# First raw-Bass version of the whole ViT block: patch embedding, CoPE attention, two layer norms and shared-plus-routed FFN, software-pipelined over groups of three images

A Trainium2 kernel in raw Bass, reviewed for correctness before it was run.

## The reference

~~~python
import numpy as np
import jax
import jax.numpy as jnp
def _softmax(x, axis=-1):
    return jax.nn.softmax(x, axis=axis)
def _gelu(x):
    return jax.nn.gelu(x, approximate=True)
def _silu(x):
    return jax.nn.silu(x)
def _sigmoid(x):
    return jax.nn.sigmoid(x)
def _layernorm(x, axis=-1, eps=1e-05):
    m = jnp.mean(x, axis=axis, keepdims=True)
    v = jnp.var(x, axis=axis, keepdims=True)
    return (x - m) / jnp.sqrt(v + eps)
def _scatter_add(tgt, idx, src, axis=0):
    return tgt.at[idx].add(src)
def _segment_sum(src, seg, n):
    return jax.ops.segment_sum(src, seg, n)
kernel_name = 'mk_vit_tower_postln_d1_tok_img1024_r4_00a3bc'
def setup_inputs(seed: int=0):
    np.random.seed(seed)
    _w = jnp.asarray
    def _rec_inputs():
        import jax
        import jax.numpy as jnp
        _rk = jax.random.key(seed)
        x = -0.00016672 + 0.999947 * jax.random.normal(jax.random.fold_in(_rk, 1), (64, 3, 96, 96), jnp.float32)
        return x
    x = _rec_inputs()
    def _L0_tok_setup():
        import jax, jax.numpy as jnp
        import numpy as np
        IMG = 96
        PATCH = 16
        C_IN = 3
        EMBED = 256
        NPH = IMG // PATCH
        NUM_PATCHES = NPH * NPH
        PATCH_DIM = PATCH * PATCH * C_IN
        key = jax.random.key(seed)
        k_x, k_w, k_b, k_cls, k_pos = jax.random.split(key, 5)
        x = jax.random.normal(k_x, (64, C_IN, IMG, IMG), dtype=jnp.float32)
        W = jax.random.normal(k_w, (EMBED, PATCH_DIM), dtype=jnp.float32) * (1.0 / np.sqrt(PATCH_DIM))
        b = jax.random.normal(k_b, (EMBED,), dtype=jnp.float32) * 0.01
        cls_token = jax.random.normal(k_cls, (1, 1, EMBED), dtype=jnp.float32) * 0.02
        pos_embed = jax.random.normal(k_pos, (1, NUM_PATCHES + 1, EMBED), dtype=jnp.float32) * 0.02
        return {'x': x, 'W': W, 'b': b, 'cls_token': cls_token, 'pos_embed': pos_embed}
    _L0_tok_all = _L0_tok_setup()
    _L0_tok_in = {k: v for k, v in _L0_tok_all.items() if k in ('W', 'b', 'cls_token', 'pos_embed')}
    del _L0_tok_all
    def _L0_attn_setup():
        import jax, jax.numpy as jnp
        import numpy as np
        HEADS = 16
        DIM_HEAD = 64
        T_MAX = DIM_HEAD
        def _cope(q, sim, pos_emb):
            G = jax.nn.sigmoid(sim)
            P = jnp.flip(jnp.cumsum(jnp.flip(G, axis=-1), axis=-1), axis=-1)
            P = jnp.minimum(P, T_MAX - 1)
            P_floor = jnp.floor(P)
            P_ceil_i = jnp.ceil(P).astype(jnp.int32)
            P_floor_i = P_floor.astype(jnp.int32)
            E = jnp.einsum('bnc,ct->bnt', q, pos_emb)
            E_ceil = jnp.take_along_axis(E, P_ceil_i, axis=-1)
            E_floor = jnp.take_along_axis(E, P_floor_i, axis=-1)
            w = P - P_floor
            return w * E_ceil + (1.0 - w) * E_floor
        key = jax.random.key(seed)
        ks = jax.random.split(key, 6)
        B, N, D = (1, 512, 256)
        inner = HEADS * DIM_HEAD
        return {'x': jax.random.normal(ks[0], (B, N, D), dtype=jnp.float32), 'Wq': jax.random.normal(ks[1], (D, inner), dtype=jnp.float32) * 0.02, 'Wkv': jax.random.normal(ks[2], (D, 2 * inner), dtype=jnp.float32) * 0.02, 'Wout': jax.random.normal(ks[3], (inner, D), dtype=jnp.float32) * 0.02, 'b_out': jnp.zeros((D,), dtype=jnp.float32), 'pos_emb': jax.random.normal(ks[4], (DIM_HEAD, T_MAX), dtype=jnp.float32) * 0.02}
    _L0_attn_all = _L0_attn_setup()
    _L0_attn_in = {k: v for k, v in _L0_attn_all.items() if k in ('Wq', 'Wkv', 'Wout', 'b_out', 'pos_emb')}
    del _L0_attn_all
    def _L0_ffn_setup():
        import jax, jax.numpy as jnp
        import numpy as np
        TOP_K = 2
        key = jax.random.key(seed)
        ks = jax.random.split(key, 8)
        B, S, H, F, E = (1, 256, 256, 256, 8)
        Fs = 2 * F
        s = lambda k, shape, scale: jax.random.normal(k, shape, dtype=jnp.float32) * scale
        return {'x': s(ks[0], (B, S, H), 1.0), 'router_w': s(ks[1], (H, E), 0.02), 'gate_w': s(ks[2], (E, H, F), 0.02), 'up_w': s(ks[3], (E, H, F), 0.02), 'down_w': s(ks[4], (E, F, H), 0.02), 'shared_gate_w': s(ks[5], (H, Fs), 0.02), 'shared_up_w': s(ks[6], (H, Fs), 0.02), 'shared_down_w': s(ks[7], (Fs, H), 0.02)}
    _L0_ffn_all = _L0_ffn_setup()
    _L0_ffn_in = {k: v for k, v in _L0_ffn_all.items() if k in ('router_w', 'gate_w', 'up_w', 'down_w', 'shared_gate_w', 'shared_up_w', 'shared_down_w')}
    del _L0_ffn_all
    return {'x': x, 'L0_tok_W': _L0_tok_in['W'], 'L0_tok_b': _L0_tok_in['b'], 'L0_tok_cls_token': _L0_tok_in['cls_token'], 'L0_tok_pos_embed': _L0_tok_in['pos_embed'], 'L0_attn_Wq': _L0_attn_in['Wq'], 'L0_attn_Wkv': _L0_attn_in['Wkv'], 'L0_attn_Wout': _L0_attn_in['Wout'], 'L0_attn_b_out': _L0_attn_in['b_out'], 'L0_attn_pos_emb': _L0_attn_in['pos_emb'], 'L0_ffn_router_w': _L0_ffn_in['router_w'], 'L0_ffn_gate_w': _L0_ffn_in['gate_w'], 'L0_ffn_up_w': _L0_ffn_in['up_w'], 'L0_ffn_down_w': _L0_ffn_in['down_w'], 'L0_ffn_shared_gate_w': _L0_ffn_in['shared_gate_w'], 'L0_ffn_shared_up_w': _L0_ffn_in['shared_up_w'], 'L0_ffn_shared_down_w': _L0_ffn_in['shared_down_w']}
def reference(x, L0_tok_W, L0_tok_b, L0_tok_cls_token, L0_tok_pos_embed, L0_attn_Wq, L0_attn_Wkv, L0_attn_Wout, L0_attn_b_out, L0_attn_pos_emb, L0_ffn_router_w, L0_ffn_gate_w, L0_ffn_up_w, L0_ffn_down_w, L0_ffn_shared_gate_w, L0_ffn_shared_up_w, L0_ffn_shared_down_w):
    import jax
    import jax.numpy as jnp
    def _L0_tok_ref(x, W, b, cls_token, pos_embed):
        import jax, jax.numpy as jnp
        import numpy as np
        IMG = 96
        PATCH = 16
        C_IN = 3
        EMBED = 256
        NPH = IMG // PATCH
        NUM_PATCHES = NPH * NPH
        PATCH_DIM = PATCH * PATCH * C_IN
        B, C, H, Wd = x.shape
        nph, npw = (H // PATCH, Wd // PATCH)
        patches = x.reshape(B, C, nph, PATCH, npw, PATCH)
        patches = patches.transpose(0, 2, 4, 1, 3, 5)
        patches = patches.reshape(B, nph * npw, C * PATCH * PATCH)
        proj = jnp.einsum('bnd,ed->bne', patches, W) + b
        cls = jnp.broadcast_to(cls_token, (B, 1, cls_token.shape[-1]))
        out = jnp.concatenate([cls, proj], axis=1) + pos_embed
        return out
    def _L0_attn_ref(x, Wq, Wkv, Wout, b_out, pos_emb):
        import jax, jax.numpy as jnp
        import numpy as np
        HEADS = 16
        DIM_HEAD = 64
        T_MAX = DIM_HEAD
        def _cope(q, sim, pos_emb):
            G = jax.nn.sigmoid(sim)
            P = jnp.flip(jnp.cumsum(jnp.flip(G, axis=-1), axis=-1), axis=-1)
            P = jnp.minimum(P, T_MAX - 1)
            P_floor = jnp.floor(P)
            P_ceil_i = jnp.ceil(P).astype(jnp.int32)
            P_floor_i = P_floor.astype(jnp.int32)
            E = jnp.einsum('bnc,ct->bnt', q, pos_emb)
            E_ceil = jnp.take_along_axis(E, P_ceil_i, axis=-1)
            E_floor = jnp.take_along_axis(E, P_floor_i, axis=-1)
            w = P - P_floor
            return w * E_ceil + (1.0 - w) * E_floor
        B, N, D = x.shape
        h, d = (HEADS, DIM_HEAD)
        scale = d ** (-0.5)
        q = x @ Wq
        kv = x @ Wkv
        k, v = jnp.split(kv, 2, axis=-1)
        def to_heads(t):
            return t.reshape(B, N, h, d).transpose(0, 2, 1, 3).reshape(B * h, N, d)
        q, k, v = (to_heads(q), to_heads(k), to_heads(v))
        sim = jnp.einsum('bid,bjd->bij', q, k) * scale
        sim = sim + _cope(q, sim, pos_emb)
        attn = jax.nn.softmax(sim, axis=-1)
        out = jnp.einsum('bij,bjd->bid', attn, v)
        out = out.reshape(B, h, N, d).transpose(0, 2, 1, 3).reshape(B, N, h * d)
        return out @ Wout + b_out
    def _L0_ffn_ref(x, router_w, gate_w, up_w, down_w, shared_gate_w, shared_up_w, shared_down_w):
        import jax, jax.numpy as jnp
        import numpy as np
        TOP_K = 2
        B, S, H = x.shape
        N = B * S
        xf = x.reshape(N, H)
        scores = jax.nn.softmax(xf @ router_w, axis=-1)
        topk_scores, topk_idx = jax.lax.top_k(scores, TOP_K)
        E = scores.shape[-1]
        combine = jnp.zeros((N, E), dtype=x.dtype).at[jnp.arange(N)[:, None], topk_idx].add(topk_scores)
        g = jnp.einsum('nh,ehf->enf', xf, gate_w)
        u = jnp.einsum('nh,ehf->enf', xf, up_w)
        y = jnp.einsum('enf,efh->enh', jax.nn.silu(g) * u, down_w)
        routed = jnp.einsum('enh,ne->nh', y, combine)
        shared = jax.nn.silu(xf @ shared_gate_w) * (xf @ shared_up_w) @ shared_down_w
        return (shared + routed).reshape(B, S, H)
    h = _L0_tok_ref(x, L0_tok_W, L0_tok_b, L0_tok_cls_token, L0_tok_pos_embed)
    h = _layernorm(h + _L0_attn_ref(h, L0_attn_Wq, L0_attn_Wkv, L0_attn_Wout, L0_attn_b_out, L0_attn_pos_emb), axis=-1)
    h = _layernorm(h + _L0_ffn_ref(h, L0_ffn_router_w, L0_ffn_gate_w, L0_ffn_up_w, L0_ffn_down_w, L0_ffn_shared_gate_w, L0_ffn_shared_up_w, L0_ffn_shared_down_w), axis=-1)
    return h
_drawn_inputs = setup_inputs
def setup_inputs(seed=0):
    import zlib
    import numpy as np
    out = dict(_drawn_inputs(seed))
    spreads = {'L0_attn_b_out': (0.0, 0.1)}
    factors = {'L0_tok_b': 5.267,
     'L0_attn_Wq': 8.0,
     'L0_attn_pos_emb': 8.0,
     'L0_ffn_router_w': 8.0,
     'L0_ffn_gate_w': 8.0,
     'L0_ffn_up_w': 8.0,
     'L0_ffn_down_w': 8.0,
     'L0_ffn_shared_gate_w': 8.0,
     'L0_ffn_shared_up_w': 8.0,
     'L0_ffn_shared_down_w': 8.0}
    for name, (base, spread) in spreads.items():
        noise = np.random.default_rng([zlib.crc32(name.encode()), seed]).standard_normal(out[name].shape)
        drawn = base * np.exp(spread * noise) if base else spread * noise
        out[name] = jnp.asarray(drawn.astype(out[name].dtype))
    for name, factor in factors.items():
        out[name] = (out[name] * factor).astype(out[name].dtype)
    return out
~~~

## The kernel

A first version; none has passed the check yet.

The kernel runs the full tower on 22 groups of three images (111 token rows), with all weights resident in SBUF and every semaphore written by hand. Attention for group t overlaps the FFN of group t-1, and the vector engine's CoPE steps are spread between the expert chunks. The CoPE gather becomes a barrel shift of a reversed position table in PSUM, driven by the bits of the ceiling of a reverse scan, followed by linear interpolation. The last group starts at image 61 so that it is full, and only image 63 is stored from it.

~~~python
from contextlib import ExitStack
import concourse.bass as bass
from concourse import mybir
ALU = mybir.AluOpType
ACT = mybir.ActivationFunctionType
F32 = mybir.dt.float32
I16 = mybir.dt.int16
U32 = mybir.dt.uint32
AX_X = mybir.AxisListType.X
def vit_tower(nc, x, tok_w, tok_b, cls_token, pos_embed, wq, wkv, wout, b_out, cope_emb,
              router_w, gate_w, up_w, down_w, sh_gate_w, sh_up_w, sh_down_w, out):
    P = 128
    IMGS, CH, SIDE, _ = x.shape
    EMB, PD = tok_w.shape
    TOK = pos_embed.shape[1]
    PATCH = 16
    NPH = SIDE // PATCH
    KE = EMB // P
    KP = PD // P
    INNER = wq.shape[1]
    DH = cope_emb.shape[0]
    HEADS = INNER // DH
    FT = INNER // P
    NEXP, _, FF = gate_w.shape
    SH = sh_gate_w.shape[1] // FF
    NFF = SH + NEXP
    TPG = 3
    ROWS = TPG * TOK
    G = -(-IMGS // TPG)
    XR = TPG * CH * NPH
    NPAT = TPG * NPH * NPH
    SL = TOK + 2
    HB = HEADS // 2
    SCALE = float(DH) ** -0.5
    RNE = 12582912.0
    EPS = 1e-5
    SHIFTS = [32, 16, 8, 4, 2]
    assert TOK + 1 < 64 and FF == 256 and EMB == 256 and ROWS <= P
    with ExitStack() as ctx:
        def sb(name, shape, dt=F32):
            return ctx.enter_context(nc.sbuf_tensor(name, shape, dt))
        def sem(name):
            return ctx.enter_context(nc.semaphore(name))
        tokT = sb("tokT", [P, KP, EMB])
        wq_sb = sb("wq_sb", [P, KE, INNER])
        wkv_sb = sb("wkv_sb", [P, KE, 2 * INNER])
        wout_sb = sb("wout_sb", [P, FT, EMB])
        gu_sb = sb("gu_sb", [P, NEXP, KE, 2, FF])
        down_sb = sb("down_sb", [P, NEXP, KE, EMB])
        sgu_sb = sb("sgu_sb", [P, SH, KE, 2, FF])
        sdown_sb = sb("sdown_sb", [P, SH * KE, EMB])
        rw_sb = sb("rw_sb", [P, KE, NEXP])
        bout_b = sb("bout_b", [P, EMB])
        pe_nat = sb("pe_nat", [TOK + 2, EMB])
        posT = sb("posT", [P, KE, TOK + 2])
        cope_nat = sb("cope_nat", [P, DH])
        ident = sb("ident", [P, P])
        same_img = sb("same_img", [P, TPG, TOK])
        cope_bd = sb("cope_bd", [P, 2, SL])
        posb = sb("posb", [P, KE, TOK])
        scan_keep = sb("scan_keep", [P, HEADS, SL])
        iota8 = sb("iota8", [P, NEXP])
        neg_half = sb("neg_half", [P, 1])
        x_sb = sb("x_sb", [XR, PATCH * SIDE])
        xp_sb = sb("xp_sb", [XR, NPH, PATCH * PATCH])
        patT = sb("patT", [P, 2, NPH, XR])
        hT = sb("hT", [P, KE, TPG, TOK])
        htok = sb("htok", [P, EMB])
        qD = sb("qD", [P, FT, TPG, ROWS])
        qT = sb("qT", [P, FT, TPG, TOK])
        kBD = sb("kBD", [P, FT, TPG, 2, TOK])
        v_sb = sb("v_sb", [P, INNER])
        th = sb("th", [P, HEADS, TOK])
        simS = sb("simS", [P, HEADS, TOK])
        gate = sb("gate", [P, HEADS, SL])
        u = sb("u", [P, HEADS, SL])
        rr = sb("rr", [P, HEADS, SL])
        dI = sb("dI", [P, HEADS, SL], I16)
        dE = sb("dE", [P, HEADS, SL], I16)
        bit = sb("bit", [P, len(SHIFTS), HEADS, SL], I16)
        q = rr
        qpos = sb("qpos", [P, HEADS, TOK], I16)
        nb = sb("nb", [P, HEADS, TOK])
        lg = sb("lg", [P, HEADS, TOK])
        attn = sb("attn", [P, HEADS, TPG, TOK])
        mx = sb("mx", [P, HEADS])
        w_nat = attn[:].rearrange("p h b j -> p (h b j)")[:, :KE * PD].rearrange("p (t d) -> p t d", t=KE)
        den = sb("den", [P, HEADS])
        rden = sb("rden", [P, HEADS])
        attnT = sb("attnT", [P, HEADS, ROWS])
        up = attnT[:].rearrange("p h r -> p (h r)")[:, :HEADS * SL].rearrange("p (h a) -> p h a", a=SL)
        o_sb = sb("o_sb", [P, INNER])
        oT = sb("oT", [P, FT, ROWS])
        res1 = sb("res1", [P, EMB])
        h1 = sb("h1", [P, EMB])
        h1T = sb("h1T", [P, KE, ROWS])
        st1 = sb("st1", [P, 6])
        mv1 = sb("mv1", [P, 2])
        ve1 = sb("ve1", [P, 1])
        rs1 = sb("rs1", [P, 1])
        st2 = sb("st2", [P, 6])
        mv2 = sb("mv2", [P, 2])
        ve2 = sb("ve2", [P, 1])
        rs2 = sb("rs2", [P, 1])
        rmax = sb("rmax", [P, 1])
        rlg = sb("rlg", [P, NEXP])
        rexp = sb("rexp", [P, NEXP])
        rsum = sb("rsum", [P, 1])
        rinv = sb("rinv", [P, 1])
        rsc = sb("rsc", [P, NEXP])
        top = sb("top", [P, 8])
        topi = sb("topi", [P, 8], U32)
        topf = sb("topf", [P, 8])
        c1 = sb("c1", [P, NEXP])
        c2 = sb("c2", [P, NEXP])
        comb = sb("comb", [P, NEXP])
        thg = sb("thg", [P, 2, FF])
        sg = sb("sg", [P, 2, FF])
        hid = sb("hid", [P, 2, FF])
        hidT = sb("hidT", [P, 2, KE, ROWS])
        res2 = sb("res2", [P, EMB])
        out_sb = sb("out_sb", [P, EMB])
        ps_g = ctx.enter_context(nc.psum_tensor("ps_g", [P, 2, 512], F32))
        ps_t = ctx.enter_context(nc.psum_tensor("ps_t", [P, 2, 512], F32))
        ps_e = ctx.enter_context(nc.psum_tensor("ps_e", [P, 2, 512], F32))
        ps_s = ctx.enter_context(nc.psum_tensor("ps_s", [P, 512], F32))
        ps_acc = ctx.enter_context(nc.psum_tensor("ps_acc", [P, 512], F32))
        w_tok = sem("w_tok")
        w_q = sem("w_q")
        w_kv = sem("w_kv")
        w_o = sem("w_o")
        w_ffn = sem("w_ffn")
        w_small = sem("w_small")
        zeroed = sem("zeroed")
        consts = sem("consts")
        setup_t = sem("setup_t")
        setup_sb = sem("setup_sb")
        tables = sem("tables")
        x_in = sem("x_in")
        xp_ready = sem("xp_ready")
        qT_ready = sem("qT_ready")
        xt_done = sem("xt_done")
        xt_sb = sem("xt_sb")
        emb_done = sem("emb_done")
        hT_ready = sem("hT_ready")
        qk_done = sem("qk_done")
        qk_sb = sem("qk_sb")
        sim_done = sem("sim_done")
        tanh_sb = sem("tanh_sb")
        sim_sb = sem("sim_sb")
        cope_done = sem("cope_done")
        v_done = sem("v_done")
        v_ready = sem("v_ready")
        ht_done = sem("ht_done")
        ht_sb = sem("ht_sb")
        htok_ready = sem("htok_ready")
        logits = sem("logits")
        attn_ready = sem("attn_ready")
        at_done = sem("at_done")
        at_sb = sem("at_sb")
        o_done = sem("o_done")
        o_ready = sem("o_ready")
        ot_done = sem("ot_done")
        ot_sb = sem("ot_sb")
        proj_done = sem("proj_done")
        res1_done = sem("res1_done")
        var1 = sem("var1")
        rstd1 = sem("rstd1")
        h1_ready = sem("h1_ready")
        h1t_done = sem("h1t_done")
        h1t_sb = sem("h1t_sb")
        rout_done = sem("rout_done")
        rlg_ready = sem("rlg_ready")
        rexp_ready = sem("rexp_ready")
        gu_done = sem("gu_done")
        thg_ready = sem("thg_ready")
        hid_ready = sem("hid_ready")
        hidt_done = sem("hidt_done")
        hidt_sb = sem("hidt_sb")
        ffn_done = sem("ffn_done")
        res2_done = sem("res2_done")
        var2 = sem("var2")
        rstd2 = sem("rstd2")
        out_ready = sem("out_ready")
        stored = sem("stored")
        dve_attn = sem("dve_attn")
        dve_ffn = sem("dve_ffn")
        DVE_ATTN = 26
        DVE_FFN = 21
        def first(g):
            return isinstance(g, int) and g == 0
        x_rows = x.rearrange("b c (r i) w -> (b c r) (i w)", i=PATCH)
        out_rows = out.rearrange("b t e -> (b t) e")
        def apart(eng):
            eng.nop(nofuse=True)
        def diagonal(ap):
            dims = list(ap.ap)
            step, n = dims[-2]
            return bass.AP(ap.tensor, ap.offset, dims[:-2] + [[step + TOK, n], [dims[-1][0], TOK]])
        block = ctx.enter_context(nc.Block())
        @block.sync
        def _(sp):
            def load_x(g, row):
                if not first(g):
                    sp.wait_ge(xp_ready, g)
                sp.dma_start(x_sb[:, :], x_rows[bass.ds(row, XR), :]).then_inc(x_in, 16)
            def store(g, row, lo, hi):
                sp.wait_ge(out_ready, g + 1)
                n = (hi - lo) // 16 * 16
                sp.dma_start(out_rows[bass.ds(row, n), :], out_sb[lo:lo + n, :]).then_inc(stored, 16)
                sp.dma_start(out_rows[bass.ds(row + n, hi - lo - n), :], out_sb[lo + n:hi, :]).then_inc(stored, 16)
            sp.dma_start(w_nat[:, :, :], tok_w.rearrange("(t p) d -> p t d", p=P)).then_inc(w_tok, 16)
            load_x(0, 0)
            sp.dma_start(pe_nat[:TOK, :], pos_embed[0]).then_inc(w_small, 16)
            sp.dma_start(pe_nat[TOK:TOK + 1, :], tok_b.rearrange("(a e) -> a e", a=1)).then_inc(w_small, 16)
            sp.dma_start(pe_nat[TOK + 1:, :], cls_token[0]).then_inc(w_small, 16)
            for h in range(2):
                sp.dma_start(cope_nat[DH * h:DH * h + DH, :], cope_emb).then_inc(w_small, 16)
            sp.dma_start(wq_sb[:, :, :], wq.rearrange("(t p) n -> p t n", p=P)).then_inc(w_q, 16)
            sp.dma_start(wkv_sb[:, :, :], wkv.rearrange("(t p) n -> p t n", p=P)).then_inc(w_kv, 16)
            sp.dma_start(wout_sb[:, :, :], wout.rearrange("(t p) n -> p t n", p=P)).then_inc(w_o, 16)
            sp.dma_start(bout_b[:, :], b_out.partition_broadcast(P)).then_inc(w_o, 16)
            sp.dma_start(rw_sb[:, :, :], router_w.rearrange("(t p) e -> p t e", p=P)).then_inc(w_ffn, 16)
            for t in range(KE):
                rows = slice(P * t, P * t + P)
                for j, w in enumerate((sh_gate_w, sh_up_w)):
                    sp.dma_start(sgu_sb[:, :, t, j, :], w[rows, :].rearrange("p (s f) -> p s f", f=FF)
                                 ).then_inc(w_ffn, 16)
                for j, w in enumerate((gate_w, up_w)):
                    sp.dma_start(gu_sb[:, :, t, j, :], w[:, rows, :].rearrange("e p f -> p e f")
                                 ).then_inc(w_ffn, 16)
                sp.dma_start(down_sb[:, :, t, :], down_w[:, rows, :].rearrange("e p n -> p e n")
                             ).then_inc(w_ffn, 16)
            sp.dma_start(sdown_sb[:, :, :], sh_down_w.rearrange("(t p) n -> p t n", p=P)).then_inc(w_ffn, 16)
            load_x(1, XR)
            with sp.Fori(2, G - 1) as t:
                load_x(t, t * XR)
                store(t - 2, (t - 2) * ROWS, 0, ROWS)
            load_x(G - 1, (IMGS - TPG) * CH * NPH)
            store(G - 3, (G - 3) * ROWS, 0, ROWS)
            store(G - 2, (G - 2) * ROWS, 0, ROWS)
            done = (G - 1) * TPG
            store(G - 1, done * TOK, (done - IMGS + TPG) * TOK, ROWS)
            sp.wait_ge(stored, 32 * G)
        N_W_FFN = 16 * (2 + 5 * KE)
        @block.gpsimd
        def _(pool):
            for buf in (qD, kBD, cope_bd, gate):
                nc.gpsimd.memset(buf[:], 0.0).then_inc(zeroed, 1)
            nc.gpsimd.memset(scan_keep[:], 1.0).then_inc(consts, 1)
            nc.gpsimd.memset(ident[:], 1.0).then_inc(consts, 1)
            nc.gpsimd.memset(same_img[:], 1.0).then_inc(consts, 1)
            nc.gpsimd.memset(neg_half[:], -0.5).then_inc(consts, 1)
            nc.gpsimd.iota(iota8[:], pattern=[[1, NEXP]], base=0, channel_multiplier=0,
                           allow_small_or_imprecise_dtypes=True).then_inc(consts, 1)
            pool.wait_ge(consts, 5)
            nc.gpsimd.affine_select(out=ident[:], in_=ident[:], compare_op=ALU.is_equal, fill=0.0, base=0,
                                    pattern=[[-1, P]], channel_multiplier=1).then_inc(consts, 1)
            nc.gpsimd.affine_select(out=same_img[:], in_=same_img[:], compare_op=ALU.is_ge, fill=0.0, base=0,
                                    pattern=[[-TOK, TPG], [0, TOK]], channel_multiplier=1).then_inc(consts, 1)
            nc.gpsimd.memset(scan_keep[:, :, SL - 1:SL], 0.0).then_inc(consts, 1)
            pool.wait_ge(consts, 8)
            nc.gpsimd.affine_select(out=same_img[:], in_=same_img[:], compare_op=ALU.is_ge, fill=0.0,
                                    base=TOK - 1, pattern=[[TOK, TPG], [0, TOK]],
                                    channel_multiplier=-1).then_inc(consts, 1)
            def regroup(g):
                pool.wait_ge(x_in, g * 16 + 16)
                if not first(g):
                    pool.wait_ge(xt_done, g * 2)
                apart(pool)
                nc.gpsimd.tensor_copy(xp_sb[:, :, :].rearrange("p r (i w) -> p r i w", w=PATCH),
                                      x_sb[:, :].rearrange("p (i r w) -> p r i w", r=NPH, w=PATCH)
                                      ).then_inc(xp_ready, 1)
            def stage1(g):
                for s in range(2):
                    pool.wait_ge(qk_sb, g * 4 + s + 1)
                    apart(pool)
                    for f in range(4 * s, 4 * s + 4):
                        ins = nc.gpsimd.tensor_copy(qT[:, f], diagonal(qD[:, f]))
                    ins.then_inc(qT_ready, 1)
                pool.wait_ge(ht_sb, g + 1)
                if first(g):
                    pool.wait_ge(w_o, 32)
                nc.gpsimd.tensor_tensor(htok[:ROWS], htok[:ROWS], bout_b[:ROWS], ALU.add).then_inc(htok_ready, 1)
            def norm(g, var, ve, rs, rstd):
                pool.wait_ge(var, g + 1)
                nc.gpsimd.tensor_tensor(rs[:ROWS], ve[:ROWS], neg_half[:ROWS], ALU.pow).then_inc(rstd, 1)
            regroup(0)
            stage1(0)
            regroup(1)
            norm(0, var1, ve1, rs1, rstd1)
            with pool.Fori(1, G - 1) as t:
                stage1(t)
                regroup(t + 1)
                norm(t - 1, var2, ve2, rs2, rstd2)
                norm(t, var1, ve1, rs1, rstd1)
            stage1(G - 1)
            norm(G - 2, var2, ve2, rs2, rstd2)
            norm(G - 1, var1, ve1, rs1, rstd1)
            norm(G - 1, var2, ve2, rs2, rstd2)
        @block.tensor
        def _(pe):
            def stage1(g):
                pe.wait_ge(xp_ready, g + 1)
                apart(pe)
                for half in range(2):
                    for c in range(NPH):
                        mm = nc.tensor.transpose(ps_g[:, half, c * XR:(c + 1) * XR],
                                                 xp_sb[:, c, P * half:P * half + P], ident[:XR, :XR])
                    mm.then_inc(xt_done, 1)
                pe.wait_ge(xt_sb, g * 2 + 2)
                pt = patT[:, :, :, :].rearrange("p h c (b k r) -> p h c b k r", b=TPG, k=CH)
                for m in range(KE):
                    for k in range(KP):
                        mm = nc.tensor.matmul(ps_t[:, 0, m * NPAT:(m + 1) * NPAT], tokT[:, k, m * P:(m + 1) * P],
                                              pt[:, k % 2, :, :, k // 2, :], start=(k == 0), stop=(k == KP - 1))
                mm.then_inc(emb_done, 1)
                pe.wait_ge(hT_ready, (g + 1) * KE)
                if first(g):
                    pe.wait_ge(w_q, 16)
                    pe.wait_ge(w_kv, 16)
                banks = [ps_t[:, 1], ps_g[:, 0], ps_g[:, 1], ps_t[:, 0]]
                for s, bank in enumerate(banks):
                    w = wq_sb if s < 2 else wkv_sb
                    for f in range(4):
                        c = (4 * (s % 2) + f) * P
                        for k in range(KE):
                            mm = nc.tensor.matmul(bank[:, f * ROWS:(f + 1) * ROWS], w[:, k, c:c + P],
                                                  hT[:, k], start=(k == 0), stop=(k == KE - 1))
                    mm.then_inc(qk_done, 1)
                pe.wait_ge(qk_sb, g * 4 + 4)
                for s, bank in enumerate([ps_t[:, 1], ps_g[:, 0]]):
                    for f in range(4):
                        for b in range(TPG):
                            mm = nc.tensor.matmul(bank[:ROWS, f * 2 * TOK:(f + 1) * 2 * TOK],
                                                  qD[:, 4 * s + f, b], kBD[:, 4 * s + f, b],
                                                  start=(b == 0), stop=(b == TPG - 1))
                    mm.then_inc(sim_done, 1)
                for s, bank in enumerate([ps_g[:, 1], ps_t[:, 0]]):
                    for k in range(KE):
                        mm = nc.tensor.matmul(bank[:ROWS], hT[:, k],
                                              wkv_sb[:, k, INNER + 512 * s:INNER + 512 * s + 512],
                                              start=(k == 0), stop=(k == KE - 1))
                    mm.then_inc(v_done, 1)
                pe.wait_ge(sim_sb, g * 2 + 1)
                for k in range(KE):
                    mm = nc.tensor.transpose(ps_t[:ROWS, 1, k * P:(k + 1) * P],
                                             hT[:, k].rearrange("p b t -> p (b t)"), ident[:])
                mm.then_inc(ht_done, 1)
                pe.wait_ge(qT_ready, g * 2 + 2)
                for f in range(FT):
                    c = f % 4 * 2 * SL
                    mm = nc.tensor.matmul(ps_e[:ROWS, f // 4, c:c + 2 * SL], qT[:, f], cope_bd[:, :, :],
                                          start=True, stop=True)
                mm.then_inc(cope_done, 1)
            def stage2(g):
                pe.wait_ge(attn_ready, g + 1)
                for s in range(4):
                    bank = (ps_g[:, s] if s < 2 else ps_t[:, s - 2])
                    for i in range(4):
                        mm = nc.tensor.transpose(bank[:ROWS, i * ROWS:(i + 1) * ROWS], attn[:ROWS, 4 * s + i],
                                                 ident[:ROWS, :ROWS])
                    mm.then_inc(at_done, 1)
                pe.wait_ge(v_ready, g * 2 + 2)
                for h in range(HEADS):
                    if h % 4 == 0:
                        pe.wait_ge(at_sb, g * 4 + h // 4 + 1)
                    mm = nc.tensor.matmul(ps_e[:ROWS, h // HB, h % HB * DH:h % HB * DH + DH], attnT[:ROWS, h],
                                          v_sb[:ROWS, h * DH:h * DH + DH], start=True, stop=True)
                    if h % HB == HB - 1:
                        mm.then_inc(o_done, 1)
                for s in range(2):
                    pe.wait_ge(o_ready, g * 2 + s + 1)
                    for f in range(4):
                        c = (4 * s + f) * P
                        mm = nc.tensor.transpose(ps_g[:, s, f * ROWS:(f + 1) * ROWS], o_sb[:ROWS, c:c + P],
                                                 ident[:ROWS, :ROWS])
                    mm.then_inc(ot_done, 1)
                if first(g):
                    pe.wait_ge(w_o, 32)
                for f in range(FT):
                    if f % 4 == 0:
                        pe.wait_ge(ot_sb, g * 2 + f // 4 + 1)
                    mm = nc.tensor.matmul(ps_s[:ROWS, :EMB], oT[:, f], wout_sb[:, f, :],
                                          start=(f == 0), stop=(f == FT - 1))
                mm.then_inc(proj_done, 1)
            def ffn(f, after):
                pe.wait_ge(h1_ready, f + 1)
                if after is not None:
                    pe.wait_ge(sim_sb, after * 2 + 2)
                for k in range(KE):
                    mm = nc.tensor.transpose(ps_g[:, 0, k * ROWS:(k + 1) * ROWS], h1[:ROWS, k * P:(k + 1) * P],
                                             ident[:ROWS, :ROWS])
                mm.then_inc(h1t_done, 1)
                pe.wait_ge(h1t_sb, f + 1)
                for k in range(KE):
                    mm = nc.tensor.matmul(ps_s[:ROWS, :NEXP], h1T[:, k], rw_sb[:, k, :],
                                          start=(k == 0), stop=(k == KE - 1))
                mm.then_inc(rout_done, 1)
                if after is not None:
                    pe.wait_ge(v_ready, after * 2 + 2)
                    pe.wait_ge(ht_sb, after + 1)
                pe.wait_ge(res2_done, f)
                def gate_up(i):
                    w = sgu_sb[:, i] if i < SH else gu_sb[:, i - SH]
                    for k in range(KE):
                        mm = nc.tensor.matmul(ps_g[:ROWS, (i + 1) % 2], h1T[:, k], w[:, k],
                                              start=(k == 0), stop=(k == KE - 1))
                    mm.then_inc(gu_done, 1)
                gate_up(0)
                gate_up(1)
                for i in range(NFF):
                    pe.wait_ge(hid_ready, f * NFF + i + 1)
                    for k in range(KE):
                        mm = nc.tensor.transpose(ps_t[:, i % 2, k * ROWS:(k + 1) * ROWS],
                                                 hid[:ROWS, i % 2, k * P:(k + 1) * P], ident[:ROWS, :ROWS])
                    mm.then_inc(hidt_done, 1)
                    if i + 2 < NFF:
                        gate_up(i + 2)
                    pe.wait_ge(hidt_sb, f * NFF + i + 1)
                    for k in range(KE):
                        w = sdown_sb[:, i * KE + k] if i < SH else down_sb[:, i - SH, k]
                        mm = nc.tensor.matmul(ps_acc[:ROWS, :EMB], hidT[:, i % 2, k], w,
                                              start=(i == 0 and k == 0), stop=(i == NFF - 1 and k == KE - 1))
                mm.then_inc(ffn_done, 1)
            pe.wait_ge(w_tok, 16)
            pe.wait_ge(consts, 9)
            for s, bank in enumerate([ps_g[:, 0], ps_g[:, 1], ps_t[:, 0]]):
                for j in range(2):
                    for m in range(KE):
                        mm = nc.tensor.transpose(bank[:, j * EMB + m * P:j * EMB + m * P + P],
                                                 w_nat[:, m, (2 * s + j) * P:(2 * s + j + 1) * P], ident[:])
                mm.then_inc(setup_t, 1)
            pe.wait_ge(w_small, 80)
            for m in range(KE):
                mm = nc.tensor.transpose(ps_t[:, 1, m * (TOK + 2):(m + 1) * (TOK + 2)],
                                         pe_nat[:, m * P:(m + 1) * P], ident[:TOK + 2, :TOK + 2])
            mm.then_inc(setup_t, 1)
            pe.wait_ge(setup_sb, 3)
            pe.wait_ge(tables, 7)
            pe.wait_ge(zeroed, 4)
            stage1(0)
            stage2(0)
            pe.wait_ge(w_ffn, N_W_FFN)
            with pe.Fori(1, G) as t:
                stage1(t)
                ffn(t - 1, t)
                stage2(t)
            ffn(G - 1, None)
        @block.scalar
        def _(act):
            def stage1(g):
                for half in range(2):
                    act.wait_ge(xt_done, g * 2 + half + 1)
                    nc.scalar.copy(patT[:, half], ps_g[:, half, :NPH * XR].rearrange("p (c n) -> p c n", n=XR)
                                   ).then_inc(xt_sb, 1)
                banks = [ps_t[:, 1], ps_g[:, 0], ps_g[:, 1], ps_t[:, 0]]
                for s, bank in enumerate(banks):
                    act.wait_ge(qk_done, g * 4 + s + 1)
                    src = bank[:, :4 * ROWS].rearrange("p (f b t) -> p f b t", f=4, b=TPG)
                    if s < 2:
                        nc.scalar.copy(diagonal(qD[:, 4 * s:4 * s + 4]), src).then_inc(qk_sb, 1)
                    else:
                        dst = kBD[:, 4 * (s - 2):4 * (s - 2) + 4]
                        nc.scalar.copy(dst[:DH, :, :, 0], src[:DH])
                        nc.scalar.copy(dst[DH:, :, :, 1], src[DH:]).then_inc(qk_sb, 1)
                for s, bank in enumerate([ps_t[:, 1], ps_g[:, 0]]):
                    act.wait_ge(sim_done, g * 2 + s + 1)
                    src = bank[:ROWS, :HB * TOK].rearrange("p (h j) -> p h j", j=TOK)
                    nc.scalar.activation(th[:ROWS, HB * s:HB * s + HB], src, ACT.Tanh, scale=0.5 * SCALE
                                         ).then_inc(tanh_sb, 1)
                    nc.scalar.mul(simS[:ROWS, HB * s:HB * s + HB], src, SCALE).then_inc(sim_sb, 1)
                for s, bank in enumerate([ps_g[:, 1], ps_t[:, 0]]):
                    act.wait_ge(v_done, g * 2 + s + 1)
                    nc.scalar.copy(v_sb[:ROWS, 512 * s:512 * s + 512], bank[:ROWS]).then_inc(v_ready, 1)
                act.wait_ge(ht_done, g + 1)
                if not first(g):
                    act.wait_ge(res1_done, g)
                nc.scalar.copy(htok[:ROWS], ps_t[:ROWS, 1, :EMB]).then_inc(ht_sb, 1)
            def stage2(g):
                for s in range(2):
                    act.wait_ge(ot_done, g * 2 + s + 1)
                    nc.scalar.copy(oT[:, 4 * s:4 * s + 4],
                                   ps_g[:, s, :4 * ROWS].rearrange("p (f r) -> p f r", f=4)).then_inc(ot_sb, 1)
            def softmax_exp(g):
                act.wait_ge(logits, g + 1)
                nc.scalar.activation(attn[:ROWS], lg[:ROWS].unsqueeze(2).to_broadcast([ROWS, HEADS, TPG, TOK]),
                                     ACT.Exp).then_inc(attn_ready, 1)
            def ffn(f, g):
                act.wait_ge(h1t_done, f + 1)
                nc.scalar.copy(h1T[:], ps_g[:, 0, :KE * ROWS].rearrange("p (k r) -> p k r", k=KE)
                               ).then_inc(h1t_sb, 1)
                def gate_tanh(i):
                    act.wait_ge(gu_done, f * NFF + i + 1)
                    nc.scalar.activation(thg[:ROWS, i % 2], ps_g[:ROWS, (i + 1) % 2, :FF], ACT.Tanh, scale=0.5
                                         ).then_inc(thg_ready, 1)
                gate_tanh(0)
                act.wait_ge(rlg_ready, f + 1)
                nc.scalar.activation(rexp[:ROWS], rlg[:ROWS], ACT.Exp, accum_out=rsum[:ROWS]
                                     ).then_inc(rexp_ready, 1)
                gate_tanh(1)
                for i in range(NFF):
                    act.wait_ge(hidt_done, f * NFF + i + 1)
                    nc.scalar.copy(hidT[:, i % 2], ps_t[:, i % 2, :KE * ROWS].rearrange("p (k r) -> p k r", k=KE)
                                   ).then_inc(hidt_sb, 1)
                    if i + 2 < NFF:
                        gate_tanh(i + 2)
                    if i == NFF - 1 and g is not None:
                        softmax_exp(g)
            act.wait_ge(setup_t, 3)
            for s, bank in enumerate([ps_g[:, 0], ps_g[:, 1], ps_t[:, 0]]):
                nc.scalar.copy(tokT[:, 2 * s:2 * s + 2], bank.rearrange("p (j e) -> p j e", j=2)
                               ).then_inc(setup_sb, 1)
            act.wait_ge(zeroed, 4)
            stage1(0)
            softmax_exp(0)
            stage2(0)
            with act.Fori(1, G) as t:
                stage1(t)
                ffn(t - 1, t)
                stage2(t)
            ffn(G - 1, None)
        @block.vector
        def _(dve):
            class Steps:
                def __init__(self, sem, per):
                    self.sem, self.per, self.n = sem, per, 0
                def did(self, ins):
                    ins.then_inc(self.sem, 1)
                    self.n += 1
                def settle(self, g):
                    dve.wait_ge(self.sem, g * self.per + self.n)
                def end(self):
                    assert self.n == self.per, (self.n, self.per)
                    self.n = 0
            A = Steps(dve_attn, DVE_ATTN)
            F = Steps(dve_ffn, DVE_FFN)
            V = nc.vector
            def embed(g):
                dve.wait_ge(emb_done, g + 1)
                for m in range(KE):
                    src = ps_t[:, 0, m * NPAT:(m + 1) * NPAT].rearrange("p (c b r) -> p c b r", c=NPH, b=TPG)
                    dst = hT[:, m, :, 1:].rearrange("p b (r c) -> p c b r", c=NPH)
                    pos = posb[:, m, 1:].rearrange("p (r c) -> p c r", c=NPH).unsqueeze(2).to_broadcast(
                        [P, NPH, TPG, NPH])
                    V.tensor_tensor(dst, src, pos, ALU.add).then_inc(hT_ready, 1)
            table = ps_e[:ROWS, :, :HB * SL].rearrange("p s (h a) -> p s h a", a=SL)
            def split(t, a0, a1):
                return t[:ROWS, :, a0:a1].rearrange("p (s h) a -> p s h a", s=2)
            def flat(t):
                return t[:ROWS].rearrange("p h a -> p (h a)")
            def cope(g, part):
                if part == 0:
                    dve.wait_ge(tanh_sb, g * 2 + 2)
                    A.did(V.tensor_scalar(gate[:ROWS, :, 1:1 + TOK], th[:ROWS], -0.5, 0.5, ALU.mult, ALU.add))
                if part == 1:
                    A.settle(g)
                    A.did(V.tensor_tensor_scan(flat(u)[:, ::-1], flat(scan_keep)[:, ::-1], flat(gate)[:, ::-1],
                                               0.0, ALU.mult, ALU.add))
                if part == 2:
                    A.settle(g)
                    A.did(V.tensor_scalar(flat(rr), flat(u), RNE, -RNE, ALU.add, ALU.add))
                    A.settle(g)
                    A.did(V.tensor_tensor(flat(up), flat(u), flat(rr), ALU.is_gt))
                    A.settle(g)
                    A.did(V.tensor_tensor(flat(dI), flat(rr), flat(up), ALU.add))
                if part == 3:
                    A.settle(g)
                    A.did(V.tensor_scalar(flat(dE), flat(dI), 62, None, ALU.bitwise_and))
                    for n, d in enumerate(SHIFTS):
                        ins = V.tensor_scalar(bit[:ROWS, n].rearrange("p h a -> p (h a)"), flat(dI), d, None,
                                              ALU.bitwise_and)
                    A.did(ins)
                    A.settle(g)
                    A.did(V.tensor_tensor(flat(q), flat(u), flat(dE), ALU.subtract))
                if part == 4:
                    dve.wait_ge(cope_done, g + 1)
                    for n, d in enumerate(SHIFTS):
                        A.settle(g)
                        apart(dve)
                        A.did(V.copy_predicated(table[:, :, :, 0:SL - d], split(bit[:, n], 0, SL - d),
                                                table[:, :, :, d:SL]))
                if part == 5:
                    A.settle(g)
                    A.did(V.tensor_scalar(qpos[:ROWS], q[:ROWS, :, 1:1 + TOK], 0.0, None, ALU.is_gt))
                    A.did(V.tensor_copy(split(nb, 0, TOK), table[:, :, :, 0:TOK]))
                    A.settle(g)
                    apart(dve)
                    A.did(V.copy_predicated(split(nb, 0, TOK), split(qpos, 0, TOK), table[:, :, :, 2:2 + TOK]))
                    A.did(V.tensor_scalar(flat(q).bitcast(U32), flat(q).bitcast(U32), 0x7FFFFFFF, None,
                                          ALU.bitwise_and))
                if part == 6:
                    centre = table[:, :, :, 1:1 + TOK]
                    A.settle(g)
                    A.did(V.tensor_tensor(split(nb, 0, TOK), split(nb, 0, TOK), centre, ALU.subtract))
                    A.settle(g)
                    A.did(V.tensor_tensor(nb[:ROWS], q[:ROWS, :, 1:1 + TOK], nb[:ROWS], ALU.mult))
                    A.settle(g)
                    A.did(V.tensor_tensor(split(nb, 0, TOK), split(nb, 0, TOK), centre, ALU.add))
                if part == 7:
                    dve.wait_ge(sim_sb, g * 2 + 2)
                    A.settle(g)
                    A.did(V.tensor_tensor(nb[:ROWS], nb[:ROWS], simS[:ROWS], ALU.add))
                    A.settle(g)
                    A.did(V.tensor_reduce(mx[:ROWS], nb[:ROWS], AX_X, ALU.max))
                    A.settle(g)
                    V.tensor_tensor(lg[:ROWS], nb[:ROWS], mx[:ROWS].unsqueeze(2).to_broadcast([ROWS, HEADS, TOK]),
                                    ALU.subtract).then_inc(logits, 1)
            def attention(g):
                dve.wait_ge(attn_ready, g + 1)
                A.did(V.tensor_reduce(den[:ROWS], attn[:ROWS, :, 0], AX_X, ALU.add))
                A.settle(g)
                A.did(V.reciprocal(rden[:ROWS], den[:ROWS]))
                keep = same_img[:ROWS].rearrange("p b j -> p (b j)").unsqueeze(1).to_broadcast([ROWS, 4, ROWS])
                for s in range(4):
                    bank = (ps_g[:, s] if s < 2 else ps_t[:, s - 2])
                    dve.wait_ge(at_done, g * 4 + s + 1)
                    V.tensor_tensor(attnT[:ROWS, 4 * s:4 * s + 4],
                                    bank[:ROWS, :4 * ROWS].rearrange("p (h r) -> p h r", h=4), keep, ALU.mult
                                    ).then_inc(at_sb, 1)
                A.settle(g)
                for s in range(2):
                    dve.wait_ge(o_done, g * 2 + s + 1)
                    scale = rden[:ROWS, HB * s:HB * s + HB].unsqueeze(2).to_broadcast([ROWS, HB, DH])
                    V.tensor_tensor(o_sb[:ROWS, 512 * s:512 * s + 512].rearrange("p (h d) -> p h d", d=DH),
                                    ps_e[:ROWS, s].rearrange("p (h d) -> p h d", d=DH), scale, ALU.mult
                                    ).then_inc(o_ready, 1)
            def norm1(g):
                dve.wait_ge(proj_done, g + 1)
                dve.wait_ge(htok_ready, g + 1)
                V.tensor_tensor(res1[:ROWS], ps_s[:ROWS, :EMB], htok[:ROWS], ALU.add).then_inc(res1_done, 1)
                dve.wait_ge(res1_done, g + 1)
                A.did(V.bn_stats(st1[:ROWS], res1[:ROWS]))
                A.settle(g)
                apart(dve)
                A.did(V.bn_aggr(mv1[:ROWS], st1[:ROWS]))
                A.settle(g)
                V.tensor_scalar(ve1[:ROWS], mv1[:ROWS, 1:2], EPS, None, ALU.add).then_inc(var1, 1)
                dve.wait_ge(rstd1, g + 1)
                V.tensor_scalar(h1[:ROWS], res1[:ROWS], mv1[:ROWS, 0:1], rs1[:ROWS], ALU.subtract, ALU.mult
                                ).then_inc(h1_ready, 1)
                A.end()
            def router(f, part):
                if part == 0:
                    dve.wait_ge(rout_done, f + 1)
                    F.did(V.tensor_reduce(rmax[:ROWS], ps_s[:ROWS, :NEXP], AX_X, ALU.max))
                    F.settle(f)
                    V.tensor_scalar(rlg[:ROWS], ps_s[:ROWS, :NEXP], rmax[:ROWS], None, ALU.subtract
                                    ).then_inc(rlg_ready, 1)
                if part == 1:
                    dve.wait_ge(rexp_ready, f + 1)
                    F.did(V.reciprocal(rinv[:ROWS], rsum[:ROWS]))
                    F.settle(f)
                    F.did(V.tensor_scalar(rsc[:ROWS], rexp[:ROWS], rinv[:ROWS], 0.5, ALU.mult, ALU.mult))
                    F.settle(f)
                    apart(dve)
                    F.did(V.max(top[:ROWS], rsc[:ROWS]))
                    F.settle(f)
                    apart(dve)
                    F.did(V.max_index(topi[:ROWS], top[:ROWS], rsc[:ROWS]))
                    F.settle(f)
                    F.did(V.tensor_copy(topf[:ROWS], topi[:ROWS]))
                    F.settle(f)
                    F.did(V.tensor_scalar(c1[:ROWS], iota8[:ROWS], topf[:ROWS, 0:1], top[:ROWS, 0:1],
                                          ALU.is_equal, ALU.mult))
                    F.did(V.tensor_scalar(c2[:ROWS], iota8[:ROWS], topf[:ROWS, 1:2], top[:ROWS, 1:2],
                                          ALU.is_equal, ALU.mult))
                    F.settle(f)
                    F.did(V.tensor_tensor(comb[:ROWS], c1[:ROWS], c2[:ROWS], ALU.add))
                    F.settle(f)
            def hidden(f, i):
                bank = ps_g[:ROWS, (i + 1) % 2]
                dve.wait_ge(thg_ready, f * NFF + i + 1)
                F.did(V.scalar_tensor_tensor(sg[:ROWS, i % 2], thg[:ROWS, i % 2], 1.0, bank[:, :FF],
                                             ALU.add, ALU.mult))
                F.settle(f)
                weight = 0.5 if i < SH else comb[:ROWS, i - SH:i - SH + 1]
                V.scalar_tensor_tensor(hid[:ROWS, i % 2], sg[:ROWS, i % 2], weight, bank[:, FF:],
                                       ALU.mult, ALU.mult).then_inc(hid_ready, 1)
            def norm2(f):
                dve.wait_ge(ffn_done, f + 1)
                V.tensor_tensor(res2[:ROWS], ps_acc[:ROWS, :EMB], h1[:ROWS], ALU.add).then_inc(res2_done, 1)
                dve.wait_ge(res2_done, f + 1)
                F.did(V.bn_stats(st2[:ROWS], res2[:ROWS]))
                F.settle(f)
                apart(dve)
                F.did(V.bn_aggr(mv2[:ROWS], st2[:ROWS]))
                F.settle(f)
                V.tensor_scalar(ve2[:ROWS], mv2[:ROWS, 1:2], EPS, None, ALU.add).then_inc(var2, 1)
                dve.wait_ge(rstd2, f + 1)
                dve.wait_ge(stored, 32 * f)
                V.tensor_scalar(out_sb[:ROWS], res2[:ROWS], mv2[:ROWS, 0:1], rs2[:ROWS], ALU.subtract, ALU.mult
                                ).then_inc(out_ready, 1)
                F.end()
            def ffn(f, g):
                router(f, 0)
                hidden(f, 0)
                router(f, 1)
                for i in range(1, NFF):
                    hidden(f, i)
                    if g is not None and i <= 8:
                        cope(g, i - 1)
            dve.wait_ge(setup_t, 4)
            dve.wait_ge(zeroed, 4)
            V.tensor_copy(posT[:], ps_t[:, 1, :KE * (TOK + 2)].rearrange("p (m t) -> p m t", m=KE)
                          ).then_inc(tables, 1)
            dve.wait_ge(tables, 1)
            for m in range(KE):
                V.tensor_scalar(posb[:, m, 1:], posT[:, m, 1:TOK], posT[:, m, TOK:TOK + 1], None, ALU.add
                                ).then_inc(tables, 1)
                V.tensor_tensor(hT[:, m, :, 0:1], posT[:, m, 0:1].unsqueeze(1).to_broadcast([P, TPG, 1]),
                                posT[:, m, TOK + 1:].unsqueeze(1).to_broadcast([P, TPG, 1]), ALU.add
                                ).then_inc(tables, 1)
            for h in range(2):
                part = slice(DH * h, DH * h + DH)
                V.tensor_copy(cope_bd[part, h, :], cope_nat[part, SL - 1::-1]).then_inc(tables, 1)
            dve.wait_ge(consts, 9)
            dve.wait_ge(tables, 7)
            embed(0)
            for part in range(8):
                cope(0, part)
            attention(0)
            norm1(0)
            with dve.Fori(1, G) as t:
                embed(t)
                ffn(t - 1, t)
                norm2(t - 1)
                attention(t)
                norm1(t)
            ffn(G - 1, None)
            norm2(G - 1)
_INS = ['x', 'L0_tok_W', 'L0_tok_b', 'L0_tok_cls_token', 'L0_tok_pos_embed', 'L0_attn_Wq', 'L0_attn_Wkv',
        'L0_attn_Wout', 'L0_attn_b_out', 'L0_attn_pos_emb', 'L0_ffn_router_w', 'L0_ffn_gate_w', 'L0_ffn_up_w',
        'L0_ffn_down_w', 'L0_ffn_shared_gate_w', 'L0_ffn_shared_up_w', 'L0_ffn_shared_down_w']
_OUTS = [((64, 37, 256), 'float32')]
def kernel(**inputs):
    import numpy as _np
    import concourse.bacc as _bacc
    from concourse import mybir as _mybir
    from concourse.bass_utils import run_bass_kernel_spmd as _run
    nc = _bacc.Bacc("TRN2", target_bir_lowering=False, num_devices=1)
    arrays, args = {}, []
    for name in _INS:
        a = _np.ascontiguousarray(inputs[name])
        arrays[f"in_{name}_dram"] = a
        args.append(nc.dram_tensor(f"in_{name}_dram", a.shape, _mybir.dt.from_np(a.dtype), kind="ExternalInput").ap())
    for i, (shape, dtype) in enumerate(_OUTS):
        dt = _mybir.dt.from_np(_np.dtype(dtype))
        args.append(nc.dram_tensor(f"out_{i}_dram", shape, dt, kind="ExternalOutput").ap())
    vit_tower(nc, *args)
    r = _run(nc, [arrays], core_ids=[0])
    got = tuple(r.results[0][f"out_{i}_dram"] for i in range(len(_OUTS)))
    return got[0]
~~~

## The check

The check is the build for the chip, then a run in the instruction-level simulator with its race detector on. The run must end, and the outputs must be finite and agree with the reference within bounds. The ways it can end:

A. it passes
B. a data race: two accesses to the same memory (SBUF, PSUM or DRAM) that nothing orders, a PSUM bank conflict among them
C. a semaphore race: a wait that different increments can meet, or an increment or clear that is not ordered with a wait and can change what the wait sees
D. deadlock or hang: instructions wait on each other for ever, whether the build finds the cycle, the simulator stops, or the run times out
E. NaN or inf turns up in an output or on the way
F. wrong values: finite, but they differ from the reference by more than the check allows
G. a read of memory that was never written or still holds another tile's data, or an access out of bounds
H. the build refuses the kernel: no space, an operand or instruction that the hardware rules do not allow, or a check of the builder such as low-precision accumulation
I. the chip stops the program with an error

## The review, before the run

**PSUM banks.** All eight banks are taken, so reuse is the first risk.
- `ps_g` at `stage1(t)`: the last reader is the `oT` copy, and PE has already waited on `ot_sb`.
- `ps_t[:, 0]`: embedding output is released by `hT_ready`, K by `qk_sb`, V by `v_ready`.
- `ps_t[:, 1]`: similarity is released by `pe.wait_ge(sim_sb, g * 2 + 1)`, `htok` by `ht_sb`.
- `ps_e`: attention output is released by `o_ready`; the CoPE table is released through `logits` and `attn_ready`.
- FFN: `h1` goes to `ps_g[:, 0]` after `sim_sb >= 2t+2`. `gate_up(i + 2)` reuses its bank after `hid_ready` for i, which also covers ACT's tanh through `thg_ready`.
- `ps_acc` waits on `res2_done`. `ps_s` is free because `h1_ready` (before the router) and `o_ready` (before the projection) follow the DVE reads.
- Accumulation groups sharing a bank run one after another, so a later `start` clears no live sum.

**Counts.**
- CoPE makes 1+1+3+3+5+4+3+2 = 22 counted steps. Attention adds 2 and norm1 adds 2, giving 26 = `DVE_ATTN`.
- FFN makes 1+1+8+9+2 = 21 = `DVE_FFN`.
- `w_ffn` has 12 loads, 192. `w_small` has 5, 80. `tables` reaches 7 and `consts` 9.
- `stored` rises 32 per group, and `32 * f` is everything issued by then, so no partial sum can meet the wait.

**Buffers reused.**
- `qD` is read by PE and Pool. ACT rewrites it after `qk_done`, which PE reaches only past its `qT_ready` wait.
- `up` aliases `attnT`. DVE has passed `emb_done` for this group, which follows PE's last `attnT` read.
- `w_nat` aliases `attn`. ACT waits on `setup_t >= 3` before any exponential.
- `htok` waits on `res1_done >= g`, and `out_sb` on `stored`.
- The first four `bit` writes carry no increment. The fifth does, on the same in-order queue.

**Deadlock.** `regroup(t+1)` needs `load_x(t+1)`, which sits behind `store(t-2)` on SP. That needs `norm2(t-2)`, finished in DVE iteration t-1. `softmax_exp` comes after ACT's last `hidT` copy, and `logits` is produced before `hidden(f, 9)`. No cycle was found.

**CoPE.**
- `gate` is 1 - sigmoid, so P = 37 - j - u and the lookup is `table[a + u]` with a = j + 1.
- u falls by at most 1 per column, so ceil(u) does too. Applied from 32 down to 2, each source column keeps the higher bits of the destination's shift.
- For odd ceil(u), q > 0 and column a+1 shares dE. For even, q <= 0 and column a-1 shares it. Both neighbours are valid.
- The largest index is 38, inside `SL` = 39. Columns 0 and 38 of `gate` are zeroed.

**Layout, numerics, uninitialised reads.**
- Patch order (c b r) matches between the moving pattern and `embed`.
- The `keep` mask removes cross-image terms, and masked values are finite, at most 1.
- The 0.5 in `rsc` and in the shared weight completes silu from tanh.
- The last store takes rows 74 to 110 to output row 63*37.
- Every PSUM range read has been written for that group.

**Operands.** No DVE instruction takes two tensor inputs from PSUM. Each matmul output fits one bank.

**Space.** SBUF needs about 211.5 KB, or 211.9 KB with padding to 32 bytes, of about 212,800. It fits, with about 1 KB spare.

**Least trust.** The in-place `V.copy_predicated(table[:, :, :, 0:SL - d], ...)` overlaps its own source in PSUM. The source lies above the destination, so ascending order is right, and PSUM rules out the two-port mode that the Trainium skill's VectorE perf-mode page shows breaking such overlaps. A builder rule could still object. Lesser doubts are GpSimd `ALU.pow`, reversed slices, and three-dimensional transpose inputs such as `attn[:ROWS, 4 * s + i]`, where the `hT` transpose flattens first.

Chances: A 0.62, B 0.08, C 0.02, D 0.04, E 0.02, F 0.07, G 0.02, H 0.12, I 0.01.
Forecast: A.

## The result

The version passed the check.

## Why

The pass covers the whole run: the build, the race detector, an end to the program, and values within bounds. No variant with a wait or step removed is shown, so the slips below are read from the code and not run.

**In-place CoPE shift.** `V.copy_predicated(table[:, :, :, 0:SL - d], ...)` reads `table[:, :, :, d:SL]`, always above the column it writes.
- `SHIFTS` runs 32 to 2. u falls by at most 1 per column, so where bit d is set, column a+d has the same higher bits as column a.
- From column 1 on, a + ceil(u) is at most 38, so a set bit d implies a <= 38 - d. The cut at `SL - d` loses nothing.
- Running the shifts from 2 up to 32 would fetch from columns whose lower bits can differ, which gives finite wrong values where they do.

**Interpolation.** `dE` drops the lowest bit. Odd ceil(u) gives q in (0, 1], and column a+1 shares `dE`. Even gives q in (-1, 0], and column a-1 shares it. The `qpos` predicate picks that neighbour. Without the zero in `scan_keep[:, :, SL - 1:SL]`, one head's sum would run into the next.

**PSUM reuse.** In the loop, `ffn` waits on `v_ready` and `ht_sb` before using the banks of V and `htok`. For group 0 there is no such `ffn` call. In `stage2(0)` the transposes write `ps_g[:, 1]`, `ps_t[:, 0]` and `ps_t[:, 1]` before `pe.wait_ge(v_ready, g * 2 + 2)`. What orders them is `pe.wait_ge(attn_ready, g + 1)`: on ACT, `softmax_exp(0)` follows every copy of `stage1(0)`. Moving the exponential ahead of the V copies would leave those banks unguarded.

**Aliases.** `up` lies in `attnT`. DVE reaches the write only after `dve.wait_ge(emb_done, g + 1)`, which PE signals after its `attnT` matmuls of the previous group. `w_nat` lies in `attn`, and ACT first waits on `setup_t` reaching 3. Buffers total 211,540 bytes per partition before padding, of about 208 KiB (212,992). Giving `w_nat` its own 6,144 bytes or `up` its own 2,496 would not fit.

**DMA counts.** `load_x` waits for `xp_ready` to reach g, so one image load is in flight and `x_in` at 16g+16 has one meaning. Each group's two stores add 32, and `dve.wait_ge(stored, 32 * f)` asks for everything issued so far. `w_small` (80), `w_o` (32) and `w_ffn` (192) are each awaited in full. DVE never waits on `w_small` directly; it reads `cope_nat` after `setup_t` reaches 4, which PE raises past its own `w_small` wait.

**Step counters.** CoPE 22 + attention 2 + `norm1` 2 = 26. Router 9 + hidden 10 + `norm2` 2 = 21. A number of `did` calls that differs from the constant trips the assert in `end()` while the program is being built; instructions issued without `did`, such as the first four `bit` writes, are not seen by it.

**Tail.** G is 22, and the last group loads images 61 to 63. Only rows 74 to 110 are stored, to output rows 2331 to 2367, so no output row is stored twice.

**Not settled.** The margin of the values is not shown. Nor is it shown which of several overlapping orderings are needed and which are spare.

## On a chip

The overlapping in-place `copy_predicated` in PSUM needs ascending order within an instruction; the Trainium skill's VectorE page measured a wrong overlap only for an SBUF `tensor_copy` in the two-port mode, a mode it says PSUM operands cannot use, so this case on silicon is open. The skill's ScalarE page gives table error for `Exp` (165 ULP measured), and nothing shown says how close the second and third router scores come or whether the simulator evaluates the same tables.

## The review in hindsight

The forecast was right. The deciding step was working the in-place shift out as arithmetic: ceil(u) falls by at most one per column, so source columns keep the higher bits and each neighbour shares `dE`. Matching 26 and 21 against the counters and closing each bank with a named semaphore disposed of most of the rest.

One flaw is real. The review wrote that `ps_t[:, 0]` is released "V by `v_ready`" and, for `ps_t[:, 1]`, "`htok` by `ht_sb`". That holds inside the loop, where `ffn` waits on both. In the prologue, `stage2(0)` runs without an `ffn` before it, and its transposes write those banks ahead of the `v_ready` wait. The order there comes from ACT's program order and `attn_ready`. The conclusion stands, but the quoted reason does not cover the first group, and peeled trips deserve their own check.

The doubts behind a builder refusal were the overlapping `copy_predicated` and, as lesser ones, operand forms such as reversed slices and `ALU.pow`. The build accepted them all, and nothing shown beforehand could have closed that doubt.

## What to carry to other kernels

When a loop is peeled, check the prologue for itself: a wait that guards a buffer in the steady trips may sit in a call that the first trip lacks. For a gather done as predicated shifts in place, prove three things with numbers: the shift order, the direction of the overlap, and that no set bit reaches past the cut range. Where DMAs share a semaphore, wait for the total of everything issued so far and check that no further DMA can be issued on it before that total is reached, since the Trainium skill's DMA page says a partial count does not tell which bytes have landed.
